# A change to a kernel

A Trainium2 kernel in raw Bass for eight cores. Each change is traced through the code before it is run; then its result is given, and at the end why.

## The inputs

From the reference program:

~~~python
kernel_name = 'mk_recurrent_d1_jaxref_1024_700f85'
~~~

The reference program's inputs, by name, type and shape, before any split over the cores:

~~~text
L0_attn_hidden_states: float32 [16, 2048, 1024]
L0_attn_Wq: float32 [1024, 1024]
L0_attn_Wk: float32 [1024, 1024]
L0_attn_Wv: float32 [1024, 1024]
L0_attn_Wc: float32 [1024, 1024]
L0_attn_terrace_mix: float32 [64]
L0_attn_index_decays: float32 [16, 64]
L0_attn_mega_decays: float32 [16]
L0_ffn_w_gate: int32 [3072, 1024]
L0_ffn_w_up: int32 [3072, 1024]
L0_ffn_w_down: int32 [1024, 3072]
~~~

## The kernel

This version passes the check below. Parts that the changes do not touch are left out, as marked.

~~~python
import numpy as np
import ml_dtypes
import concourse.bass as bass
import concourse.mybir as mybir
from concourse.bass_utils import run_bass_kernel_spmd
F32 = mybir.dt.float32
BF16 = mybir.dt.bfloat16
I32 = mybir.dt.int32
U8 = mybir.dt.uint8
AF = mybir.ActivationFunctionType
ALU = mybir.AluOpType
AXX = mybir.AxisListType.X
bf = ml_dtypes.bfloat16
NB, L, D, H, DH, SEG, R, NCH, FF = 2, 2048, 1024, 16, 64, 64, 32, 16, 3072
EPS_LN = 1e-5
EPS_W = 1e-5
NEG = -1e30
LN2 = 0.6931471805599453
C_TANH = 1.0 / 254.0
C_OUT = 0.5 / 127.0 ** 3
NHC = 24
PERM = [15 - j // 2 if j % 2 == 0 else j // 2 for j in range(16)]
POS = {c: j for j, c in enumerate(PERM)}
UNITS = [(0, 0, "W", 0, 0), (1, 1, "H", 15, 0), (2, 2, "H", 1, 0), (3, 0, "H", 15, 1), (4, 1, "H", 14, 0),
# ... lines 25 to 29 left out
UNIT_AT = {u[0]: u for u in UNITS}
PIECES = [u for u in UNITS if u[2] != "T"]
NPC = len(PIECES)
PIDX = {(k, c, a): x for x, (h, sl, k, c, a) in enumerate(PIECES)}
G_END = (PIDX[("H", 3, 0)] + 1, NPC)
CW = 576
PCS_END = ((15, 0), (15, 2), (14, 2), (6, 2))
E_OFF = {c: 64 * c * (c - 1) for c in range(16)}
E_LEN = 64 * 16 * 15
def piece_span(c, part):
    return (0, min(1024, 128 * c)) if part == 0 else (1024, 128 * c - 1024)
def vw_table():
    out = []
    for m in range(16):
        out.append((1, m, max(16, 2 * m + 1), 7 + m // 2, 9 + m // 2))
    for m in range(8):
        out.append((0, m, 0 if m == 0 else 2 * m + 1, 15 + m // 2, 20 + m // 4))
    return out
VW = vw_table()
NVW = len(VW)
NVB = 8
NWG = 4
SH = 12
HS_PCS = (26, 27, 2, 3)
HS_PCE, HS_W, HS_WE = 4, 5, 6
HS_KVE = (22, 17)
HS_Y = (23, 18)
HS_YE = (24, 19)
class Chain:
    def __init__(self, eng, sem):
        self.eng, self.sem, self.n = eng, sem, 0
        self.at = (sem, 0)
    def did(self, inst, sem=None, count=0):
        if sem is None:
            self.n += 1
            sem, count = self.sem, self.n
        inst.then_inc(sem, 1)
        self.at = (sem, count)
    def ready(self):
        self.after(self.at)
    def after(self, at):
        if at[1] > 0:
            self.eng.wait_ge(*at)
class K:
    def __init__(self):
        self.nc = nc = bass.Bass("TRN2", target_bir_lowering=False)
        self._declare_io()
        self._alloc_sbuf()
        self._alloc_psum()
        names = ["bar", "const", "su_a", "su_v", "su_p", "vself", "aself", "pself",
                 "wqkv", "wc", "cl0", "cl1", "cs0", "cs1",
                 "st", "mv", "rs", "lnx", "lntr", "lncp", "xns",
                 "qk", "qe", "ke", "kt", "kte", "ve", "sq0", "sq1", "skt0", "skt1", "sv0", "sv1", "sv2",
                 "S", "mx", "ex", "df", "fx", "C", "rt", "ews", "ewt", "ewe", "pcs", "pce", "w", "we",
                 "vw", "kv", "kve", "y", "ye", "yo0", "yo1",
                 "ld0", "ld1", "lt0", "lt1", "lk0", "lk1",
                 "gu", "th", "a", "dn", "wf", "t2", "g", "go0", "go1", "lw0", "lw1", "lw2", "lw3", "wd0", "wd1", "wd2", "wd3", "xb",
                 "fy0", "fy1", "s", "sx", "xo"]
        names += ["x%d" % i for i in range(8)] + ["fx%d" % i for i in range(4)] + ["fo%d" % i for i in range(4)]
        self.sem = {n: nc.alloc_semaphore("s_" + n) for n in names}
    def _declare_io(self):
        nc = self.nc
        t = lambda n, s, d, k: nc.dram_tensor(n, s, d, kind=k).ap()
        ei = "ExternalInput"
        self.x = t("x", [NB, L, D], F32, ei)
        self.wqT = t("wqT", [128, 8, D], F32, ei)
        self.wkT = t("wkT", [128, 8, D], F32, ei)
        self.wvT = t("wvT", [128, 8, D], F32, ei)
        self.wcT = t("wcT", [128, 8, D], F32, ei)
        self.wguT = t("wguT", [NHC, 128, 2048], I32, ei)
        self.wdT = t("wdT", [NHC, 128, D], I32, ei)
        self.tm_col = t("tm_col", [128, 1], F32, ei)
        self.tm_row = t("tm_row", [128, SEG], F32, ei)
        self.idec_c = t("idec_c", [128, H], F32, ei)
        self.idec_r = t("idec_r", [128, H * SEG], F32, ei)
        self.mdec_r = t("mdec_r", [128, H], F32, ei)
        self.c_id = t("c_id", [128, 128], BF16, ei)
        self.c_half = t("c_half", [128, 2], F32, ei)
        self.c_hm = t("c_hm", [128, SEG], BF16, ei)
        self.c_hu = t("c_hu", [128, 128], BF16, ei)
        self.c_wm0 = t("c_wm0", [128, 192], BF16, ei)
        self.c_wm = t("c_wm", [128, 192], BF16, ei)
        self.c_pw = t("c_pw", [128, 128], F32, ei)
        self.c_bd = t("c_bd", [128, 128], F32, ei)
        self.out = t("out", [NB, L, D], F32, "ExternalOutput")
        i = "Internal"
        self.scr_gu = t("scr_gu", [NHC, 128, 2048], BF16, i)
        self.scr_wd = t("scr_wd", [2, 128, NHC, 512], BF16, i)
        self.xnD = t("xnD", [NB, 4, 128, 8 * 512], BF16, i)
        self.qD = t("qD", [NB, 8, 128, L], BF16, i)
        self.qtD = t("qtD", [NB, 8, 128, L], BF16, i)
        self.kD = t("kD", [NB, 8, 128, L], BF16, i)
        self.ktD = t("ktD", [NB, 8, 128, NCH * 128], BF16, i)
        self.vD = t("vD", [NB, 8, 128, NCH * 128], BF16, i)
        self.yD = t("yD", [NB, 8, 128, L], BF16, i)
        self.gD = t("gD", [NB, L, D], BF16, i)
    def _alloc_sbuf(self):
        nc = self.nc
        A = lambda n, s, d: nc.alloc_sbuf_tensor(n, s, d).ap()
        self.id_sb = A("id_sb", [128, 128], BF16)
        self.half_sb = A("half_sb", [128, 2], F32)
        self.hm_sb = A("hm_sb", [128, SEG], BF16)
        self.hu_sb = A("hu_sb", [128, 128], BF16)
        self.wm0_sb = A("wm0_sb", [128, 192], BF16)
        self.wm_sb = A("wm_sb", [128, 192], BF16)
# ... lines 135 to 149 left out
        SIZE = 194 * 1024
# ... lines 151 to 153 left out
        self.at = 0
        def carve(n, dt):
            o = self.at // width[dt]
            self.at += n * width[dt]
            assert self.at <= SIZE, (self.at, SIZE)
            return views[dt][:, o:o + n]
        self.at = 0
# ... lines 161 to 175 left out
        self.at = 16 * 1024
# ... lines 177 to 184 left out
        self.at = (self.at + 63) // 64 * 64
        end_ln = self.at
        self.stag = [carve(3 * 2048, BF16) for _ in range(2)]
        self.at = end_ln - 8 * 4096 - 2 * 2048 - 512
        self.at = (16 + 48 + 32) * 1024
# ... lines 190 to 194 left out
        self.at = end_ln + 2 * 3 * 4096
        self.v_st = [carve(D, BF16) for _ in range(3)]
        self.at = 0
        self.qd = [carve(L, BF16) for _ in range(2)]
        self.kd = [carve(L, BF16) for _ in range(2)]
        self.qtd = [carve(L, BF16) for _ in range(2)]
        self.kt = [carve(L, BF16) for _ in range(2)]
# ... lines 202 to 219 left out
        self.at = 0
# ... lines 221 to 227 left out
    def _alloc_psum(self):
        nc = self.nc
        P = lambda n, s, d: nc.alloc_psum_tensor(n, s, d).ap()
        self.ps_s = P("ps_s", [128, 2048], F32)
        self.ps_xy = P("ps_xy", [128, 1024], F32)
        self.ps_pm = P("ps_pm", [128, 1024], F32)
        self.ps_x, self.ps_y = self.ps_xy[:, 0:512], self.ps_xy[:, 512:1024]
        self.ps_p, self.ps_m = self.ps_pm[:, 0:512], self.ps_pm[:, 512:1024]
        self.slot = [self.ps_s[:, 0:1024], self.ps_s[:, 1024:2048]]
        self.ps_mb = self.ps_m.bitcast(BF16)
        self.ps_pb = self.ps_p.bitcast(BF16)
        self.ring = (self.slot[0], self.slot[1], self.ps_p)
    def barrier(self, e, k):
        e.drain().then_inc(self.sem["bar"], 1)
        e.wait_ge(self.sem["bar"], 5 * (k + 1))
    def build(self):
        with self.nc.Block() as blk:
            @blk.tensor
            def _(t):
                self.pe_program(t)
            @blk.vector
            def _(v):
                self.dve_program(v)
            @blk.scalar
            def _(s):
                self.act_program(s)
            @blk.gpsimd
            def _(g):
                self.pool_program(g)
            @blk.sync
            def _(sy):
                self.sp_program(sy)
        return self.nc
    def wtile(self, kk):
        return (kk // 2) * 512 + (kk % 2) * 192
    def dup(self, t):
        return t.unsqueeze(2).broadcast_to([128, t.shape[1], 2])
# ... lines 265 to 279 left out
                    g.wait_ge(s["fo%d" % (lc % 4)], 16 * (4 * b + lc // 4))
                g.tensor_tensor(out=self.of[lc % 4], in0=self.tf[lc % 2], in1=self.xf[lc % 4],
                                op=ALU.add).then_inc(s["xo"], 1)
            self.barrier(g, 4 * b + 3)
    def pool_weights(self, g, b):
        s = self.sem
        if b == 0:
            g.memset(self.zero_sb, 0.0).then_inc(s["su_p"], 1)
            g.memset(self.Call, 0.0).then_inc(s["su_p"], 1)
        for dst, src in zip(self.wq_sb, (self.wqT, self.wkT, self.wvT)):
            g.dma_start(out=dst.rearrange("p (c m) -> p c m", c=8), in_=src).then_inc(s["wqkv"], 16)
        if b == 0:
            self.pool_cast(g, 0, 2)
        if b == 0:
            self.pool_cast(g, 2, 4)
        g.wait_ge(s["wqkv"], 48 * (b + 1))
    def pool_cast(self, g, i0, i1):
        s = self.sem
        for i in range(i0, i1):
            slot = i % 2
            if i >= 2:
                g.wait_ge(s["cs%d" % slot], 16 * self.cast_stores(i))
            stg = self.stag[slot]
            if i < 8:
                g.dma_start(out=stg.rearrange("p (u m) -> p u m", u=3),
                            in_=self.wguT[3 * i:3 * i + 3].rearrange("u p m -> p u m")
                            ).then_inc(s["cl%d" % slot], 16)
            else:
                j = i - 8
                g.dma_start(out=stg.rearrange("p (u m) -> p u m", u=6),
                            in_=self.wdT[6 * j:6 * j + 6].rearrange("u p m -> p u m")
                            ).then_inc(s["cl%d" % slot], 16)
    def pool_main(self, g, b):
        s = self.sem
        for par in range(2):
            g.memset(self.Ews[par], 0.0)
        g.memset(self.Ew, 0.0).then_inc(s["su_p"], 1)
        g.wait_ge(s["su_p"], 3 + b)
        for i in range(17):
            n = b * H + i
            for hs in range(32):
                if i < 16 and hs in (20, 22):
                    self.pool_ews(g, b, n, (hs - 20) // 2)
                if i > 0 and hs in (1, 3):
                    self.pool_ews(g, b, n - 1, 2 + hs // 2)
                if i == 16 and hs == 4:
                    g.wait_ge(s["pcs"], 4 * H * (b + 1))
                    g.dma_start(out=self.wc_sb.rearrange("p (c m) -> p c m", c=8),
                                in_=self.wcT).then_inc(s["wc"], 16)
                if i > 0 and hs in (HS_YE[1] + 1, HS_YE[0] + 1):
                    jp = 1 if hs == HS_YE[1] + 1 else 0
                    m = n - 1
                    hh = m % H
                    g.wait_ge(s["ye"], 2 * m + (1 if jp == 1 else 2))
                    for half in range(2):
                        t0 = 1024 * jp + 512 * half
                        g.dma_start(out=self.yD[b, hh // 2, 64 * (hh % 2):64 * (hh % 2) + 64, t0:t0 + 512],
                                    in_=self.y_st[jp][64 * half:64 * half + 64, :]).then_inc(s["yo%d" % jp], 16)
                self.pool_ffn(g, b, i, hs)
        for jp in range(2):
            g.wait_ge(s["yo%d" % jp], 32 * (b + 1) * H)
        for j in range(2):
            g.wait_ge(s["go%d" % j], 16 * 16 * (b + 1))
    def pool_ews(self, g, b, n, q):
        s = self.sem
        gq = 4 * n + q
        g.wait_ge(s["rt"], 2 * n + q // 2 + 1)
        if gq - 2 >= 4 * b * H:
            g.wait_ge(s["ewt"], gq - 1)
        g.tensor_tensor(
            out=self.Ews[q % 2].rearrange("p (c m) -> p c m", c=4)[:, :, 64:256],
            in0=self.Ew[:, 1024 * q:1024 * q + 1024].rearrange("p (c m) -> p c m", c=4)[:, :, 64:256],
            in1=self.rt[q // 2][:, 4 * (q % 2):4 * (q % 2) + 4].unsqueeze(2).broadcast_to([128, 4, 192]),
            op=ALU.mult).then_inc(s["ews"], 1)
    def pool_ffn(self, g, b, i, hs):
        s = self.sem
        o = self.dn_done(i, hs)
        if o is None:
            return
        blk = o // 8
        O = 32 * b + o
        tc, dh = o % 4, (o % 8) // 4
        t0 = 512 * blk + 128 * tc
        g.wait_ge(s["g"], O + 1)
        g.dma_start(out=self.gD[b, t0:t0 + 128, 512 * dh:512 * dh + 512],
                    in_=self.g_st[o % 2]).then_inc(s["go%d" % (o % 2)], 16)
    def ffn_part(self, p):
        if p < 0 or p >= 256:
            return ("no", 0, 0)
        blk, G, q = p // 64, (p // 16 % 4) * 4 + p % 16 // 4, p % 4
        if G < 12:
            return ("gu", blk * NHC + 2 * G + q // 2, q % 2)
        return ("dn", blk * 8 + 2 * (G - 12) + q // 2, q % 2)
    def dn_done(self, i, hs):
        kind, u, part = self.ffn_part(i * 16 + hs // 2 - 1 - SH)
        return u if hs % 2 == 0 and kind == "dn" and part == 1 else None
    def sp_program(self, sy):
        s = self.sem
        for dst, src in ((self.id_sb, self.c_id), (self.half_sb, self.c_half), (self.hm_sb, self.c_hm), (self.hu_sb, self.c_hu),
                         (self.wm0_sb, self.c_wm0), (self.wm_sb, self.c_wm), (self.tw_col, self.tm_col),
                         (self.tmr_sb, self.tm_row), (self.idc_sb, self.idec_c), (self.idr_sb, self.idec_r),
                         (self.mdr_sb, self.mdec_r), (self.pw_sb, self.c_pw), (self.bd_sb, self.c_bd)):
            sy.dma_start(out=dst, in_=src).then_inc(s["const"], 16)
        for b in range(NB):
# ... lines 384 to 397 left out
            for p in range(8):
                j = p % 2
                u = 8 * b + p
                sy.wait_ge(s["qe"], 2 * u + 2)
                sy.dma_start(out=self.qD[b, p], in_=self.q_st[j]).then_inc(s["sq%d" % j], 16)
                sy.dma_start(out=self.qtD[b, p], in_=self.qt_st[j]).then_inc(s["sq%d" % j], 16)
                sy.wait_ge(s["ke"], 2 * u + 2)
                sy.dma_start(out=self.kD[b, p], in_=self.k_st[j]).then_inc(s["sq%d" % j], 16)
                if p > 0:
                    self.sp_kt(sy, b, p - 1)
# ... lines 408 to 440 left out
    def v_count(self, b, n, j):
        return b * len(range(j, NCH, 3)) + len(range(j, n, 3))
    def cast_stores(self, i):
        return i // 2 + max(0, i // 2 - 4)
    def sp_xn(self, sy, b, q):
        s = self.sem
        sy.wait_ge(s["lncp"], b * NCH + 4 * q + 4)
        sy.dma_start(out=self.xnD[b, q].rearrange("p (c m) -> p c m", c=8),
                     in_=self.xn.rearrange("p (c m) -> p c m", c=8)[:, :, 512 * q:512 * q + 512]
                     ).then_inc(s["xns"], 16)
    def sp_kt(self, sy, b, p):
        s = self.sem
        sy.wait_ge(s["kte"], 8 * b + p + 1)
        sy.dma_start(out=self.ktD[b, p], in_=self.kt_st[p % 2]).then_inc(s["skt%d" % (p % 2)], 16)
# ... lines 455 to 464 left out
                for dh in range(2):
                    inst = sy.dma_start(
                        out=self.scr_wd[dh, :, 6 * j:6 * j + 6, :],
                        in_=self.stag[slot].rearrange("p (u m) -> p u m", u=6)[:, :, 512 * dh:512 * dh + 512])
                    inst.then_inc(s["cs%d" % slot], 16)
    def sp_main(self, sy, b):
        s = self.sem
        if b == 0:
            for j in range(2):
                sy.wait_ge(s["cs%d" % j], 16 * 8)
        self.sp_heads(sy, b, 0)
        self.sp_block(sy, b, 0)
        for u in range(NWG - 1):
            self.sp_gu(sy, b, u)
        for i in range(17):
            if i < 15:
                self.sp_heads(sy, b, i + 1)
            if i < 16:
                self.sp_qt(sy, b, i)
            for c in range(NCH):
                kind, u, part = self.ffn_part(16 * i + c - SH)
                if kind == "gu" and part == 0:
                    if u % NHC == 0 and u > 0:
                        self.sp_wd(sy, b, u // NHC, 0)
                    if u + NWG - 1 < 4 * NHC:
                        self.sp_gu(sy, b, u + NWG - 1)
                if kind == "gu" and part == 1 and u % NHC == NHC - 1 and u // NHC < 3:
                    self.sp_block(sy, b, u // NHC + 1, after=u)
                if kind == "dn" and u % 8 == 3 and part == 1:
                    self.sp_wd(sy, b, u // 8, 1)
    def sp_heads(self, sy, b, i):
        s = self.sem
        n = b * H + i
        j = i % 2
        if i >= 2:
            sy.wait_ge(s["S"], NPC * (n - 1))
        p, r0 = i // 2, 64 * (i % 2)
        for half in range(2):
            sy.dma_start(out=self.qd[j][64 * half:64 * half + 64, :],
                         in_=self.qD[b, p, r0:r0 + 64, :]).then_inc(s["ld%d" % j], 16)
            sy.dma_start(out=self.kd[j][64 * half:64 * half + 64, :],
                         in_=self.kD[b, p, r0:r0 + 64, :]).then_inc(s["ld%d" % j], 16)
    def sp_qt(self, sy, b, i):
        s = self.sem
        n = b * H + i
        j = i % 2
        p, r0 = i // 2, 64 * (i % 2)
        if i >= 2:
            sy.wait_ge(s["y"], 2 * (n - 1))
        for half in range(2):
            sy.dma_start(out=self.qtd[j][64 * half:64 * half + 64, :],
                         in_=self.qtD[b, p, r0:r0 + 64, :]).then_inc(s["lt%d" % j], 16)
        if i % 2 == 0:
            if i >= 4:
                sy.wait_ge(s["y"], 2 * (n - 2))
            sy.dma_start(out=self.kt[p % 2], in_=self.ktD[b, p]).then_inc(s["lk%d" % (p % 2)], 16)
            sy.dma_start(out=self.v[p % 2], in_=self.vD[b, p]).then_inc(s["lk%d" % (p % 2)], 16)
    def sp_gu(self, sy, b, u):
        s = self.sem
        U = 4 * NHC * b + u
        if U >= NWG:
            sy.wait_ge(s["gu"], 2 * (U - NWG + 1))
        sy.dma_start(out=self.wgu[U % NWG], in_=self.scr_gu[u % NHC]).then_inc(s["lw%d" % (U % NWG)], 16)
    def sp_block(self, sy, b, blk, after=None):
        s = self.sem
        if after is not None:
            sy.wait_ge(s["gu"], 2 * (4 * NHC * b + after + 1))
        sy.dma_start(out=self.xb, in_=self.xnD[b, blk]).then_inc(s["xb"], 16)
        if blk == 0:
            self.sp_wd(sy, b, 0, 0)
    def sp_wd(self, sy, b, blk, dh):
        s = self.sem
        B = 4 * b + blk
        for q in range(4):
            if dh == 0:
                if blk > 0 and q == 0:
                    sy.wait_ge(s["dn"], 8 * B)
            elif q < 3:
# ... lines 543 to 589 left out
                         scale=self.lnm[:, h:h + 1]).then_inc(s["su_a"], 1)
    def act_proj(self, a, b):
        s = self.sem
        for p in range(9):
            j = p % 2
            if p > 0:
                self.act_kt(a, b, p - 1)
            if p == 8:
                break
            u = 8 * b + p
            if p >= 2:
                a.wait_ge(s["sq%d" % j], 48 * (4 * b + p // 2))
            for half in range(2):
                gi = 48 * b + 4 * p + 2 + half
                a.wait_ge(s["qk"], gi + 1)
                a.activation(out=self.k_st[j][:, 1024 * half:1024 * half + 1024], in_=self.pair(gi),
                             func=AF.Copy).then_inc(s["ke"], 1)
        for lc in range(NCH):
            gi = 48 * b + 32 + lc
            a.wait_ge(s["qk"], gi + 1)
            if lc >= 3:
                a.wait_ge(s["sv%d" % (lc % 3)], 16 * self.v_count(b, lc, lc % 3))
            a.activation(out=self.v_st[lc % 3], in_=self.pair(gi), func=AF.Copy).then_inc(s["ve"], 1)
    def act_kt(self, a, b, p):
        s = self.sem
        j = p % 2
        a.wait_ge(s["kt"], 8 * b + p + 1)
        if p >= 2:
            a.wait_ge(s["skt%d" % j], 16 * (4 * b + p // 2))
        a.activation(out=self.kt_st[j][:, 0:1024], in_=self.ps_pb, func=AF.Copy)
        a.activation(out=self.kt_st[j][:, 1024:2048], in_=self.ps_mb, func=AF.Copy).then_inc(s["kte"], 1)
    def pair(self, gi):
        k = gi % 3
        return (self.slot[0], self.slot[1], self.ps_xy)[k]
    def act_main(self, a, b):
        s = self.sem
        a.wait_ge(s["su_p"], 3 + b)
        for i in range(17):
            n = b * H + i
            for hs in range(32):
                self.act_ffn(a, b, i, hs)
                if i < 16 and hs in (16, 30):
                    self.act_factor(a, n, hs // 30)
                if i > 0:
                    self.act_second(a, n - 1, hs)
                if hs not in UNIT_AT:
                    continue
                h, sl, kind, c, part = UNIT_AT[hs]
                if kind == "T":
                    if c < 2 and i < 16:
                        self.act_ewt(a, n, c)
                    if c >= 2 and i > 0:
                        self.act_ewt(a, n - 1, c)
                elif i < 16:
                    if kind == "W":
                        self.act_window(a, n, c, sl)
                    else:
                        self.act_piece(a, n, c, part, sl)
    def act_window(self, a, n, q, sl):
        s = self.sem
        hp = n % 2
        a.wait_ge(s["mx"], NPC * n + PIDX[("W", q, 0)] + 1)
        if n > 0:
            a.wait_ge(s["pcs"], 4 * (n - 1) + q + 1)
            a.wait_ge(s["ews"], 4 * (n - 1) + q + 1)
        for kk in range(4):
            j = 4 * q + kk
            o = self.wtile(kk)
            inst = a.activation(out=self.Ew[:, 256 * j + 64:256 * j + 256], in_=self.ring[sl][:, o:o + 192],
                                func=AF.Exp, bias=self.nm[hp][:, 32 + j:33 + j],
                                accum_out=self.acc[hp][:, 32 + j:33 + j])
        inst.then_inc(s["ex"], 1)
    def act_piece(self, a, n, c, part, sl):
        s = self.sem
        hp, j = n % 2, 16 * part + POS[c]
        m0, w = piece_span(c, part)
        e0 = E_OFF[c] + m0
        a.wait_ge(s["mx"], NPC * n + PIDX[("H", c, part)] + 1)
        a.activation(out=self.E[:, e0:e0 + w], in_=self.ring[sl][:, 0:w], func=AF.Exp,
                     bias=self.nm[hp][:, j:j + 1], accum_out=self.acc[hp][:, j:j + 1]).then_inc(s["ex"], 1)
    def act_factor(self, a, n, g):
        s = self.sem
        a.wait_ge(s["df"], 2 * n + g + 1)
        if n > 0:
            a.wait_ge(s["C"], 2 * (n - 1) + g + 1)
        a.activation(out=self.f[g], in_=self.diff[g], func=AF.Exp).then_inc(s["fx"], 1)
    def act_ewt(self, a, n, q):
        s = self.sem
        a.wait_ge(s["ewt"], 4 * n + q + 1)
        if n > 0:
            a.wait_ge(s["y"], 2 * n)
        a.activation(out=self.EwT[:, 768 * q:768 * q + 768], in_=self.ps_pb[:, 0:768],
                     func=AF.Copy).then_inc(s["ewe"], 1)
# ... lines 683 to 709 left out
    def act_ffn(self, a, b, i, hs):
        s = self.sem
        if hs % 2 == 0:
            kind, u, part = self.ffn_part(16 * i + hs // 2 - SH)
            if kind == "gu" and part == 1:
                U = 4 * NHC * b + u
# ... lines 716 to 720 left out
        if o is not None:
            O = 32 * b + o
# ... lines 723 to 727 left out
    def dve_program(self, v):
        ch = Chain(v, self.sem["vself"])
        self.dve_setup(v, ch)
        for b in range(NB):
            self.dve_ln(v, ch, b)
            self.barrier(v, 4 * b)
            self.dve_proj(v, ch, b)
            self.barrier(v, 4 * b + 1)
            self.dve_main(v, ch, b)
            self.barrier(v, 4 * b + 2)
            self.dve_out(v, ch, b)
            self.barrier(v, 4 * b + 3)
    def dve_setup(self, v, ch):
        s = self.sem
        def op(inst):
            ch.did(inst)
            ch.ready()
# ... lines 745 to 791 left out
                   s["mv"], 4 * b + q + 1)
            if q > 0:
                self.dve_xn(v, ch, b, q - 1)
            v.wait_ge(s["rs"], 4 * b + q + 1)
            ch.did(v.reciprocal(out=self.rstd[q % 2], in_=self.rstd[q % 2]))
            ch.ready()
            ch.did(v.scalar_tensor_tensor(out=self.nmr[q % 2].unsqueeze(2), in0=mvv[:, :, 0:1], scalar=-1.0,
                                          in1=self.rstd[q % 2].unsqueeze(2), op0=ALU.mult, op1=ALU.mult),
                   s["st"], 4 * b + q + 1)
        self.dve_xn(v, ch, b, 3)
    def dve_xn(self, v, ch, b, q):
        s = self.sem
        xnv = self.xn.rearrange("p (c m) -> p c m", c=8)
        for lc in range(4 * q, 4 * q + 4):
            it = b * NCH + lc
            v.wait_ge(s["lntr"], it + 1)
            ch.did(v.tensor_copy(out=xnv[:, :, lc * 128:lc * 128 + 128],
                                 in_=(self.ps_pb if lc % 2 == 0 else self.ps_mb)
                                 .rearrange("p (c m) -> p c m", c=8)), s["lncp"], it + 1)
    def dve_proj(self, v, ch, b):
        s = self.sem
        for p in range(8):
            j = p % 2
            if p >= 2:
                v.wait_ge(s["sq%d" % j], 48 * (4 * b + p // 2))
            for half in range(2):
                gi = 48 * b + 4 * p + half
                v.wait_ge(s["qk"], gi + 1)
                cols = slice(1024 * half, 1024 * half + 1024)
                ch.did(v.tensor_scalar_mul(out=self.q_st[j][:, cols], in0=self.pair(gi), scalar1=0.125))
                ch.did(v.tensor_tensor(out=self.qt_st[j][:, cols].rearrange("p (r l) -> p r l", l=SEG),
                                       in0=self.pair(gi).rearrange("p (r l) -> p r l", l=SEG),
                                       in1=self.omt.unsqueeze(1).broadcast_to([128, 16, SEG]), op=ALU.mult),
                       s["qe"], 16 * b + 2 * p + half + 1)
    def dve_main(self, v, ch, b):
        s = self.sem
        v.wait_ge(s["su_p"], 3 + b)
        for i in range(17):
            n = b * H + i
            m = n - 1
            for hs in range(32):
                self.dve_ffn(v, ch, b, i, hs)
                if i < 16:
                    if hs in (15, 29):
                        self.dve_nmin(v, ch, n, hs // 29)
                    if hs in (18, 31):
                        self.dve_facc(v, ch, n, hs // 31)
                    if hs == 19:
                        self.dve_rr(v, ch, n, 0)
                    if hs == 20:
                        self.dve_fr(v, ch, n, 0)
                if i > 0:
                    if hs == 0:
                        self.dve_rr(v, ch, m, 1)
                    if hs == 1:
                        self.dve_C(v, ch, m, 1)
                if i < 16 and hs in UNIT_AT:
                    h, sl, kind, c, part = UNIT_AT[hs]
                    if kind == "W":
                        self.dve_window(v, ch, n, c, sl)
                    if kind == "H":
                        self.dve_piece(v, ch, n, c, part, sl)
                if i < 16:
                    if hs in (15, 29):
                        self.dve_diff(v, ch, n, hs // 29)
                    if hs in (18, 31):
                        self.dve_Z(v, ch, n, hs // 31)
                    if hs == 19:
                        self.dve_rt(v, ch, n, 0)
                    if hs == 20:
                        self.dve_C(v, ch, n, 0)
                if i > 0:
                    if hs == 0:
                        self.dve_fr(v, ch, m, 1)
                        self.dve_rt(v, ch, m, 1)
                    self.dve_vw(v, ch, m, hs)
    def dve_window(self, v, ch, n, q, sl):
        s = self.sem
        x = PIDX[("W", q, 0)]
        v.wait_ge(s["S"], NPC * n + x + 1)
        ps = self.ring[sl].rearrange("p (k m) -> p k m", k=2)[:, :, 0:384].rearrange("p k (j m) -> p k j m", j=2)
        ch.did(v.tensor_reduce(out=self.nm[n % 2][:, 32 + 4 * q:36 + 4 * q].rearrange("p (k j) -> p k j", k=2),
                               in_=ps, axis=AXX, op=ALU.max, negate=True), s["mx"], NPC * n + x + 1)
        self.at_max = ch.at
    def dve_piece(self, v, ch, n, c, part, sl):
        s = self.sem
        x = PIDX[("H", c, part)]
        j = 16 * part + POS[c]
        m0, w = piece_span(c, part)
        v.wait_ge(s["S"], NPC * n + x + 1)
        ch.did(v.tensor_reduce(out=self.nm[n % 2][:, j:j + 1], in_=self.ring[sl][:, 0:w], axis=AXX, op=ALU.max,
                               negate=True), s["mx"], NPC * n + x + 1)
        self.at_max = ch.at
    def group(self, t, g, k):
        return t.rearrange("p (t j) -> p t j", j=16)[:, 0:k, 8 * g:8 * g + 8]
    def dve_nmin(self, v, ch, n, g):
        ch.after(self.at_max)
        ch.did(v.tensor_reduce(out=self.nmin, in_=self.group(self.nm[n % 2], g, 3).rearrange("p t j -> p j t"),
                               axis=AXX, op=ALU.min))
        self.at_nmin = ch.at
    def dve_diff(self, v, ch, n, g):
        s = self.sem
        ch.after(self.at_nmin)
        if n > 0:
            v.wait_ge(s["fx"], 2 * (n - 1) + g + 1)
        ch.did(v.tensor_tensor(out=self.diff[g].rearrange("p (t j) -> p t j", t=3),
                               in0=self.nmin.unsqueeze(1).broadcast_to([128, 3, 8]),
                               in1=self.group(self.nm[n % 2], g, 3), op=ALU.subtract), s["df"], 2 * n + g + 1)
    def dve_facc(self, v, ch, n, g):
        s = self.sem
        v.wait_ge(s["fx"], 2 * n + g + 1)
        v.wait_ge(s["ex"], NPC * n + G_END[g])
        ch.did(v.tensor_tensor(out=self.facc.rearrange("p (t j) -> p t j", t=3),
                               in0=self.f[g].rearrange("p (t j) -> p t j", t=3),
                               in1=self.group(self.acc[n % 2], g, 3), op=ALU.mult))
        self.at_facc = ch.at
    def dve_Z(self, v, ch, n, g):
        ch.after(self.at_facc)
        ch.did(v.reduce_sum(out=self.acc[n % 2][:, 48 + 8 * g:56 + 8 * g],
                            in_=self.facc.rearrange("p (t j) -> p j t", t=3), axis=AXX))
        self.at_Z = ch.at
    def dve_rr(self, v, ch, n, g):
        ch.after(self.at_Z)
        ch.did(v.reciprocal(out=self.rr.rearrange("p (t j) -> p t j", t=2),
                            in_=self.acc[n % 2].rearrange("p (t j) -> p t j", t=4)[:, 2:4, 8 * g:8 * g + 8]))
        self.at_rr = ch.at
    def dve_rt(self, v, ch, n, g):
        s = self.sem
        ch.after(self.at_rr)
        if n > 0:
            v.wait_ge(s["ews"], 4 * (n - 1) + 2 * g + 2)
        ch.did(v.tensor_scalar_mul(out=self.rt[g], in0=self.rr[:, 0:8], scalar1=self.tw_col), s["rt"], 2 * n + g + 1)
    def dve_fr(self, v, ch, n, g):
        ch.after(self.at_rr)
        ch.did(v.tensor_tensor(out=self.fr.rearrange("p (t j) -> p t j", t=3),
                               in0=self.f[g].rearrange("p (t j) -> p t j", t=3),
                               in1=self.rr[:, 8:16].unsqueeze(1).broadcast_to([128, 3, 8]), op=ALU.mult))
        self.at_fr = ch.at
# ... lines 930 to 949 left out
        for k, (jp, M, lo, at, on_pe) in enumerate(VW):
# ... lines 951 to 967 left out
    def dve_ffn(self, v, ch, b, i, hs):
        s = self.sem
        p = i * 16 + hs // 2 - SH
        if hs % 2 == 1:
            kind, u, part = self.ffn_part(p)
            if kind == "gu" and part == 1:
                U = 4 * NHC * b + u
# ... lines 975 to 978 left out
        if hs % 2 == 0:
            kind, u, part = self.ffn_part(p - 1)
            if kind == "gu" and part == 1:
                U = 4 * NHC * b + u
# ... lines 983 to 989 left out
        if o is not None:
            O = 32 * b + o
# ... lines 992 to 997 left out
    def dve_out(self, v, ch, b):
        s = self.sem
        for lc in range(NCH):
            it = b * NCH + lc
            v.wait_ge(s["s"], it + 1)
            v.wait_ge(s["fx%d" % (lc % 4)], 32 * (4 * b + lc // 4 + 1))
            if lc >= 2:
                v.wait_ge(s["xo"], it - 1)
            ch.did(v.scalar_tensor_tensor(out=self.tf[lc % 2], in0=self.pair4(lc), scalar=0.5 * C_OUT, in1=self.gf[lc % 4],
                                          op0=ALU.mult, op1=ALU.mult), s["sx"], it + 1)
    def pair4(self, lc):
        return (self.slot[0], self.slot[1], self.ps_xy, self.ps_pm)[lc % 4]
    def pe_program(self, t):
        s = self.sem
        t.wait_ge(s["const"], 16 * 13)
        for b in range(NB):
            for lc in range(NCH):
# ... lines 1015 to 1019 left out
                for dc in range(8):
                    mm = t.matmul(bank[:, dc * 128:dc * 128 + 128], self.xt[lc % 2][:, dc * 128:dc * 128 + 128],
                                  self.id_sb, start=True, stop=True, is_transpose=True)
                mm.then_inc(s["lntr"], 1)
            self.barrier(t, 4 * b)
            self.pe_proj(t, b)
# ... lines 1026 to 1029 left out
            for lc in range(NCH):
# ... lines 1031 to 1036 left out
                for oh in range(2):
                    for jc in range(8):
                        mm = t.matmul(self.pair4(lc)[:, 512 * oh:512 * oh + 512],
                                      self.yf[q % 2][:, 512 * jc + 128 * (lc % 4):512 * jc + 128 * (lc % 4) + 128],
                                      self.wc_sb[:, D * jc + 512 * oh:D * jc + 512 * oh + 512],
                                      start=jc == 0, stop=jc == 7)
                mm.then_inc(s["s"], 1)
            self.barrier(t, 4 * b + 3)
    def proj_freed(self, t, b, gi):
        s = self.sem
        p, k = gi // 4, gi % 4
        if gi >= 32:
            t.wait_ge(s["ve"], b * NCH + gi - 31)
        elif k < 2:
            t.wait_ge(s["qe"], 16 * b + 2 * p + k + 1)
        else:
            t.wait_ge(s["ke"], 16 * b + 2 * p + k - 1)
    def pe_proj(self, t, b):
        s = self.sem
        t.wait_ge(s["wqkv"], 48 * (b + 1))
        for gi in range(48):
            if gi >= 3:
                self.proj_freed(t, b, gi - 3)
            ps = self.pair(48 * b + gi)
            if gi < 32:
                p, j, half = gi // 4, (gi % 4) // 2, gi % 2
                for dc in range(8):
                    for k in range(2):
                        c0 = dc * L + 1024 * half + 512 * k
                        mm = t.matmul(ps[:, 512 * k:512 * k + 512],
                                      self.wq_sb[j][:, dc * D + 128 * p:dc * D + 128 * p + 128],
                                      self.xn[:, c0:c0 + 512], start=dc == 0, stop=dc == 7)
            else:
                lc = gi - 32
                for dc in range(8):
                    for k in range(2):
                        mm = t.matmul(ps[:, 512 * k:512 * k + 512],
                                      self.xn[:, dc * L + 128 * lc:dc * L + 128 * lc + 128],
                                      self.wq_sb[2][:, dc * D + 512 * k:dc * D + 512 * k + 512],
                                      start=dc == 0, stop=dc == 7)
            mm.then_inc(s["qk"], 1)
            if gi % 4 == 0 and 4 <= gi <= 32:
                p = gi // 4 - 1
                t.wait_ge(s["ke"], 16 * b + 2 * p + 2)
                if p > 0:
                    t.wait_ge(s["kte"], 8 * b + p)
                for lc in range(NCH):
                    bank = self.ps_pb if lc < 8 else self.ps_mb
                    mm = t.matmul(bank[:, (lc % 8) * 128:(lc % 8) * 128 + 128],
                                  self.k_st[p % 2][:, 128 * lc:128 * lc + 128], self.id_sb,
                                  start=True, stop=True, is_transpose=True)
                mm.then_inc(s["kt"], 1)
    def pe_main(self, t, b):
        s = self.sem
        for i in range(17):
            n = b * H + i
            for hs in range(32):
                if i < 16 and hs == 0:
                    t.wait_ge(s["ld%d" % (i % 2)], 64 * (8 * b + i // 2 + 1))
                if hs in UNIT_AT:
                    h, sl, kind, c, part = UNIT_AT[hs]
                    if kind == "T":
                        if c < 2 and i < 16:
                            self.pe_ewt(t, n, c)
                        if c >= 2 and i > 0:
                            self.pe_ewt(t, n - 1, c)
                    elif i < 16:
                        self.slot_free(t, n, hs)
                        if kind == "W":
                            self.pe_window(t, n, c, sl)
                        else:
                            self.pe_piece(t, n, c, part, sl)
                if i < 16 and hs in HS_PCS[0:2]:
                    self.pe_pcs(t, n, HS_PCS.index(hs))
                if i > 0 and hs in HS_PCS[2:4]:
                    self.pe_pcs(t, n - 1, HS_PCS.index(hs))
                if i > 0:
                    self.pe_second(t, b, n - 1, hs)
                self.pe_ffn(t, b, i, hs)
    def slot_free(self, t, n, hs):
        s = self.sem
        x = UNITS.index(UNIT_AT[hs])
        sl = UNITS[x][1]
        before = [u for u in UNITS[:x] if u[1] == sl]
        nb = n
        if not before:
            before, nb = [u for u in UNITS if u[1] == sl], n - 1
        h, sl, kind, c, part = before[-1]
        if kind == "T":
            k = 4 * (nb if c < 2 else nb - 1) + c + 1
            if k > 0:
                t.wait_ge(s["ewe"], k)
        elif nb >= 0:
            t.wait_ge(s["ex"], NPC * nb + PIDX[(kind, c, part)] + 1)
    def pe_window(self, t, n, q, sl):
        s = self.sem
        ps = self.ring[sl]
        qd, kd = self.qd[n % 2], self.kd[n % 2]
        for kk in (0, 2, 1, 3):
            c = PERM[4 * q + kk]
            o = self.wtile(kk)
            rb = 64 * (kk // 2)
            qc = qd[rb:rb + 64, 128 * c:128 * c + 128]
            if c == 0:
                t.matmul(ps[:, o:o + 64], qc, kd[rb:rb + 64, 0:64], start=kk % 2 == 0, stop=False)
                t.matmul(ps[:, o + 64:o + 192], qc, kd[rb:rb + 64, 0:128], start=False, stop=False)
            else:
                t.matmul(ps[:, o:o + 192], qc, kd[rb:rb + 64, 128 * c - 64:128 * c + 128], start=kk % 2 == 0,
                         stop=False)
        for kk in range(4):
            o = self.wtile(kk)
            mm = t.matmul(ps[:, o:o + 192], self.id_sb, (self.wm0_sb if PERM[4 * q + kk] == 0 else self.wm_sb),
                          start=False, stop=kk % 2 == 1)
        mm.then_inc(s["S"], 1)
    def pe_piece(self, t, n, c, part, sl):
        s = self.sem
        m0, w = piece_span(c, part)
        ps = self.ring[sl]
        qd, kd = self.qd[n % 2], self.kd[n % 2]
        masked = m0 + w == 128 * c
        for k in range((w + 511) // 512):
            rb = 64 * k
            e = min(512, w - 512 * k)
            mm = t.matmul(ps[:, 512 * k:512 * k + e], qd[rb:rb + 64, 128 * c:128 * c + 128],
                          kd[rb:rb + 64, m0 + 512 * k:m0 + 512 * k + e], start=True,
                          stop=not (masked and 512 * k + e == w))
        if masked:
            rb = 64 * ((w - 1) // 512)
            mm = t.matmul(ps[:, w - 64:w], self.hu_sb[rb:rb + 64, :], self.hm_sb[rb:rb + 64, :], start=False, stop=True)
        mm.then_inc(s["S"], 1)
    def pe_pcs(self, t, n, q):
        s = self.sem
        t.wait_ge(s["C"], 2 * n + q // 2 + 1)
        if q == 0:
            if n % H > 0:
                t.wait_ge(s["ye"], 2 * n)
            t.matmul(self.ps_m, self.zero_sb, self.T4[:, 0:512], start=True, stop=False)
        for pos in range(4 * q, 4 * q + 4):
            for part, buf, m0, m1, off in self.pcs_tiles(pos):
                m = m0
                while m < m1:
                    j = m // 512
                    e = min(m1, 512 * (j + 1))
                    mm = t.matmul(self.ps_m[32 * j:32 * j + 32, m - 512 * j:e - 512 * j],
                                  self.Call[:, CW * part + 32 * pos:CW * part + 32 * pos + 32],
                                  buf[:, off + m:off + e], start=False,
                                  stop=(pos, part) == PCS_END[j], tile_position=(0, 32 * j))
                    m = e
        mm.then_inc(s["pcs"], 1)
    def pcs_tiles(self, pos):
        c = PERM[pos]
        out = []
        if c > 0:
            out.append((0, self.E, 0, min(1024, 128 * c), E_OFF[c]))
        if c > 8:
            out.append((1, self.E, 1024, 128 * c, E_OFF[c]))
        out.append((2, self.Ew, max(0, 128 * c - 64), 128 * c + 128, 256 * pos + 128 - 128 * c))
        return out
    def pe_ewt(self, t, n, q):
        s = self.sem
        t.wait_ge(s["ews"], 4 * n + q + 1)
        x = [u[2:4] for u in UNITS].index(("T", q))
        h, sl, kind, c, part = [u for u in UNITS[:x] if u[1] == 2][-1]
        if q < 2:
            t.wait_ge(s["ex"], NPC * n + PIDX[(kind, c, part)] + 1)
# ... lines 1202 to 1205 left out
        src = self.Ews[q % 2]
        for kk in range(4):
            t.matmul(self.ps_pb[:, 192 * kk:192 * kk + 64], src[0:64, 256 * kk:256 * kk + 128],
                     self.id_sb[0:64, 0:64], start=True, stop=True, is_transpose=True)
        for kk in range(4):
            mm = t.matmul(self.ps_pb[:, 192 * kk + 64:192 * kk + 192], src[:, 256 * kk + 128:256 * kk + 256],
                          self.id_sb, start=True, stop=True, is_transpose=True)
        mm.then_inc(s["ewt"], 1)
    def pe_second(self, t, b, m, hs):
        s = self.sem
# ... lines 1216 to 1218 left out
        if hs == HS_W:
            t.wait_ge(s["pce"], m + 1)
            for mc in range(4):
                mm = t.matmul(self.ps_m[:, 128 * mc:128 * mc + 128], self.pcs_sb[:, 128 * mc:128 * mc + 128],
                              self.T4[:, 128 * h:128 * h + 128], start=True, stop=True)
            mm.then_inc(s["w"], 1)
        for k, (jp, M, lo, at, on_pe) in enumerate(VW):
            if on_pe != hs:
# ... lines 1227 to 1236 left out
            if lo < b0 + 8:
                mm = t.matmul(self.ps_m[0:64, 64 * (lo - b0):512], kt, self.vwb[n % NVB][:, 64 * (lo - b0):512],
                              start=M == 0, stop=M == 8 * jp + 3)
            l1 = max(lo, b0 + 8)
            mm = t.matmul(self.ps_m[64:128, 64 * (l1 - b0 - 8):512], kt, self.vwb[n % NVB][:, 64 * (l1 - b0):1024],
                          start=M == 0, stop=M == 8 * jp + 7, tile_position=(0, 64))
            mm.then_inc(s["kv"], 1)
        for jp in range(2):
            if hs == HS_Y[jp]:
                self.pe_y(t, b, m, jp)
    def pe_y(self, t, b, m, jp):
# ... lines 1248 to 1258 left out
        for rr in range(8):
            for half in range(2):
                r = 16 * jp + 8 * half + rr
                rb = 64 * half
                t.matmul(self.ps_m[rb:rb + 64, 64 * rr:64 * rr + 64], self.kv_sb[jp][rb:rb + 64, 64 * rr:64 * rr + 64],
                         self.qtd[m % 2][rb:rb + 64, 64 * r:64 * r + 64], start=rr == 0, stop=False,
                         tile_position=(rb, rb))
        for kk in range(4):
            for half in range(2):
                c = 8 * jp + 4 * half + kk
                o = 192 * POS[c]
                rb = 64 * half
                if c > 0:
                    t.matmul(self.ps_m[rb:rb + 64, 128 * kk:128 * kk + 64], v[:, 128 * (c - 1) + vo:128 * (c - 1) + vo + 64],
                             ew[:, o:o + 64], start=False, stop=False, tile_position=(0, rb))
                mm = t.matmul(self.ps_m[rb:rb + 64, 128 * kk:128 * kk + 128], v[:, 128 * c + vo:128 * c + vo + 64],
                              ew[:, o + 64:o + 192], start=False, stop=kk == 3, tile_position=(0, rb))
        mm.then_inc(s["y"], 1)
    def pe_ffn(self, t, b, i, hs):
        s = self.sem
        kind, u, part = self.ffn_part(16 * i + hs // 2 - SH)
        half = hs % 2
        if kind == "no":
            return
        if kind == "gu":
            U = 4 * NHC * b + u
            uu, blk = u % NHC, u // NHC
            if half == 0:
                if part == 0:
                    t.wait_ge(s["lw%d" % (U % NWG)], 16 * (U // NWG + 1))
# ... lines 1289 to 1292 left out
                elif U > 0:
                    t.wait_ge(s["a"], 2 * U - 1 + part)
            ps = self.ps_x if part == 0 else self.ps_y
            for dc in range(4 * half, 4 * half + 4):
                mm = t.matmul(ps, self.wgu[U % NWG][:, 1024 * part + 128 * dc:1024 * part + 128 * dc + 128],
                              self.xb[:, 512 * dc:512 * dc + 512], start=dc == 0, stop=dc == 7)
            if half == 1:
                mm.then_inc(s["gu"], 1)
            return
        O = 32 * b + u
        o, blk = u % 8, u // 8
        tc, dh = o % 4, o // 4
        ps = self.ps_x if o % 2 == 0 else self.ps_y
        q = 2 * part + half
        if q == 0:
            if o < 2:
# ... lines 1309 to 1313 left out
        for hc in range(6 * q, 6 * q + 6):
            mm = t.matmul(ps, self.h[:, 512 * hc + 128 * tc:512 * hc + 128 * tc + 128],
                          self.wd[:, 512 * hc:512 * hc + 512], start=hc == 0, stop=hc == 23)
        if q == 3:
            mm.then_inc(s["dn"], 1)
        elif o == 3:
            mm.then_inc(s["wf"], 1)
def _consts():
    i = np.arange(128)
# ... lines 1323 to 1331 left out
    same = i[:, None] // 32 == i[None, :] // 32
    r0, r1 = i[:, None] % 32, i[None, :] % 32
    below = same & (r0 < r1)
    c_pw = np.where(below, r1 - 1 - r0, 0).astype(np.float32)
    half = np.stack([i < 64, i >= 64], axis=1).astype(np.float32)
    return dict(c_id=np.eye(128, dtype=bf), c_half=half, c_hm=c_hm.astype(bf), c_hu=c_hu.astype(bf), c_wm0=c_wm0.astype(bf),
                c_wm=c_wm.astype(bf), c_pw=c_pw, c_bd=below.astype(np.float32))
def _tiles(w):
    n_out, n_in = w.shape
    return np.ascontiguousarray(w.reshape(n_out, n_in // 128, 128).transpose(2, 1, 0))
# ... lines 1342 to 1364 left out
~~~

## The check

Each version is built for the chip and then run in the instruction-level simulator with its race detector on. The run must end, and the outputs must be finite and agree with the reference within bounds. A version can fail by a data race, a semaphore race, a deadlock, NaN or inf, wrong values, a read of memory that it has not written, or a refusal by the build. The simulator fills memory that was never written with NaN and refuses most reads of bytes that still belong to an earlier tile.

## Change 1, to the kernel above

~~~diff
--- before.py
+++ after.py
@@ -82,7 +82,7 @@
                  "qk", "qe", "ke", "kt", "kte", "ve", "sq0", "sq1", "skt0", "skt1", "sv0", "sv1", "sv2",
                  "S", "mx", "ex", "df", "fx", "C", "rt", "ews", "ewt", "ewe", "pcs", "pce", "w", "we",
                  "vw", "kv", "kve", "y", "ye", "yo0", "yo1",
-                 "ld0", "ld1", "lt0", "lt1", "lk0", "lk1",
+                 "ld0", "ld1", "lp0", "lp1", "lt0", "lt1", "lk0", "lk1",
                  "gu", "th", "a", "dn", "wf", "t2", "g", "go0", "go1", "lw0", "lw1", "lw2", "lw3", "wd0", "wd1", "wd2", "wd3", "xb",
                  "fy0", "fy1", "s", "sx", "xo"]
         names += ["x%d" % i for i in range(8)] + ["fx%d" % i for i in range(4)] + ["fo%d" % i for i in range(4)]
@@ -314,7 +314,10 @@
         for par in range(2):
             g.memset(self.Ews[par], 0.0)
         g.memset(self.Ew, 0.0).then_inc(s["su_p"], 1)
-        g.wait_ge(s["su_p"], 3 + b)
+        g.wait_ge(s["su_p"], 3 + 3 * b)
+        for j in range(2):
+            g.memset(self.qd[j][64 - 64 * j:128 - 64 * j, :], 0.0).then_inc(s["su_p"], 1)
+        g.wait_ge(s["su_p"], 5 + 3 * b)
         for i in range(17):
             n = b * H + i
             for hs in range(32):
@@ -498,12 +501,11 @@
         j = i % 2
         if i >= 2:
             sy.wait_ge(s["S"], NPC * (n - 1))
-        p, r0 = i // 2, 64 * (i % 2)
-        for half in range(2):
-            sy.dma_start(out=self.qd[j][64 * half:64 * half + 64, :],
-                         in_=self.qD[b, p, r0:r0 + 64, :]).then_inc(s["ld%d" % j], 16)
-            sy.dma_start(out=self.kd[j][64 * half:64 * half + 64, :],
-                         in_=self.kD[b, p, r0:r0 + 64, :]).then_inc(s["ld%d" % j], 16)
+        p = i // 2
+        sy.dma_start(out=self.qd[j][64 * j:64 * j + 64, :],
+                     in_=self.qD[b, p, 64 * j:64 * j + 64, :]).then_inc(s["ld%d" % j], 16)
+        if j == 0:
+            sy.dma_start(out=self.kd[p % 2], in_=self.kD[b, p]).then_inc(s["lp%d" % (p % 2)], 16)
     def sp_qt(self, sy, b, i):
         s = self.sem
         n = b * H + i
@@ -623,7 +625,7 @@
         return (self.slot[0], self.slot[1], self.ps_xy)[k]
     def act_main(self, a, b):
         s = self.sem
-        a.wait_ge(s["su_p"], 3 + b)
+        a.wait_ge(s["su_p"], 3 + 3 * b)
         for i in range(17):
             n = b * H + i
             for hs in range(32):
@@ -825,7 +827,7 @@
                        s["qe"], 16 * b + 2 * p + half + 1)
     def dve_main(self, v, ch, b):
         s = self.sem
-        v.wait_ge(s["su_p"], 3 + b)
+        v.wait_ge(s["su_p"], 3 + 3 * b)
         for i in range(17):
             n = b * H + i
             m = n - 1
@@ -1088,11 +1090,13 @@
                 mm.then_inc(s["kt"], 1)
     def pe_main(self, t, b):
         s = self.sem
+        t.wait_ge(s["su_p"], 5 + 3 * b)
         for i in range(17):
             n = b * H + i
             for hs in range(32):
                 if i < 16 and hs == 0:
-                    t.wait_ge(s["ld%d" % (i % 2)], 64 * (8 * b + i // 2 + 1))
+                    t.wait_ge(s["ld%d" % (i % 2)], 16 * (8 * b + i // 2 + 1))
+                    t.wait_ge(s["lp%d" % (i // 2 % 2)], 16 * (4 * b + i // 4 + 1))
                 if hs in UNIT_AT:
                     h, sl, kind, c, part = UNIT_AT[hs]
                     if kind == "T":
@@ -1131,18 +1135,16 @@
     def pe_window(self, t, n, q, sl):
         s = self.sem
         ps = self.ring[sl]
-        qd, kd = self.qd[n % 2], self.kd[n % 2]
-        for kk in (0, 2, 1, 3):
+        qd, kd = self.qd[n % 2], self.kd[n // 2 % 2]
+        for kk in range(4):
             c = PERM[4 * q + kk]
             o = self.wtile(kk)
-            rb = 64 * (kk // 2)
-            qc = qd[rb:rb + 64, 128 * c:128 * c + 128]
+            qc = qd[:, 128 * c:128 * c + 128]
             if c == 0:
-                t.matmul(ps[:, o:o + 64], qc, kd[rb:rb + 64, 0:64], start=kk % 2 == 0, stop=False)
-                t.matmul(ps[:, o + 64:o + 192], qc, kd[rb:rb + 64, 0:128], start=False, stop=False)
+                t.matmul(ps[:, o:o + 64], qc, kd[:, 0:64], start=kk % 2 == 0, stop=False)
+                t.matmul(ps[:, o + 64:o + 192], qc, kd[:, 0:128], start=False, stop=False)
             else:
-                t.matmul(ps[:, o:o + 192], qc, kd[rb:rb + 64, 128 * c - 64:128 * c + 128], start=kk % 2 == 0,
-                         stop=False)
+                t.matmul(ps[:, o:o + 192], qc, kd[:, 128 * c - 64:128 * c + 128], start=kk % 2 == 0, stop=False)
         for kk in range(4):
             o = self.wtile(kk)
             mm = t.matmul(ps[:, o:o + 192], self.id_sb, (self.wm0_sb if PERM[4 * q + kk] == 0 else self.wm_sb),
@@ -1152,17 +1154,15 @@
         s = self.sem
         m0, w = piece_span(c, part)
         ps = self.ring[sl]
-        qd, kd = self.qd[n % 2], self.kd[n % 2]
+        qd, kd = self.qd[n % 2], self.kd[n // 2 % 2]
         masked = m0 + w == 128 * c
         for k in range((w + 511) // 512):
-            rb = 64 * k
             e = min(512, w - 512 * k)
-            mm = t.matmul(ps[:, 512 * k:512 * k + e], qd[rb:rb + 64, 128 * c:128 * c + 128],
-                          kd[rb:rb + 64, m0 + 512 * k:m0 + 512 * k + e], start=True,
+            mm = t.matmul(ps[:, 512 * k:512 * k + e], qd[:, 128 * c:128 * c + 128],
+                          kd[:, m0 + 512 * k:m0 + 512 * k + e], start=True,
                           stop=not (masked and 512 * k + e == w))
         if masked:
-            rb = 64 * ((w - 1) // 512)
-            mm = t.matmul(ps[:, w - 64:w], self.hu_sb[rb:rb + 64, :], self.hm_sb[rb:rb + 64, :], start=False, stop=True)
+            mm = t.matmul(ps[:, w - 64:w], self.hu_sb, self.hm_sb, start=False, stop=True)
         mm.then_inc(s["S"], 1)
     def pe_pcs(self, t, n, q):
         s = self.sem
~~~

### Trace

1. The diff, hunk by hunk.
 - Names: `lp0`, `lp1` are added to the semaphore list.
 - `pool_main`: the self wait becomes `3 + 3 * b`; two memsets on half of each `qd[j]` each increment `su_p`; then a wait for `5 + 3 * b`.
 - `sp_heads`: one DMA of 64 rows into `qd[j]`; on even heads one 128-row DMA into `kd[p % 2]` on `lp`.
 - `act_main`, `dve_main`: `su_p` threshold `3 + 3 * b`.
 - `pe_main`: a new `su_p` wait, `ld` in units of 16, and an `lp` wait.
 - `pe_window`: kk order 0,1,2,3, K = 128, `kd[n // 2 % 2]`.
 - `pe_piece`: K = 128, and the mask matmul takes all 128 rows of `hu_sb` and `hm_sb`.

2. Semaphore budget. The list holds 86 names with the two new ones, plus 8 `x`, 4 `fx` and 4 `fo`, giving 102. The Trainium skill gives 256 per core. The new names are reached as `"lp%d" % (p % 2)` and `"lp%d" % (i // 2 % 2)`, both 0 or 1.

3. `su_p` by hand. With b = 0, `pool_weights` gives 1 and 2 (`zero_sb`, `Call`), `Ew` gives 3, and the two `qd` memsets give 4 and 5. With b = 1, the first two are skipped, `Ew` gives 6, and the memsets give 7 and 8. Thresholds: 3 and 6 for Pool, ACT and DVE; 5 and 8 for Pool and PE. Could ACT in b = 1 pass at 6 on a `qd` increment? No: those of b = 0 stop at 5, and Pool waited for 5 before its main loop. Could 4 or 5 arrive ahead of `Ew`? Pool stops at `g.wait_ge(s["su_p"], 3 + 3 * b)` before issuing them, so threshold 3 means exactly the three memsets. PE at 5 needs both `qd` memsets whichever finishes first. Some lines of `pe_program` and `pool_program` are left out; no other `su_p` wait is printed.

4. Can the new PE wait hang? `t.wait_ge(s["su_p"], 5 + 3 * b)` depends on three groups of Pool memsets, none of which waits for PE's main phase. Pool's own waits there are only on its own `su_p`. No cycle arises.

5. Who owns each row of `qd`? For j = 0, the memset slice `64 - 64*j : 128 - 64*j` is rows 64..127 and the DMA writes rows 0..63. For j = 1 the memset takes 0..63 and the DMA 64..127. The writers touch disjoint partitions, so SP's first `sp_heads` may overlap the memsets freely. Later heads write the same DMA half again, leaving the zero half intact through the batch. All 128 rows are thus written before PE reads: zeros by `su_p`, data by `ld`.

6. What else uses the bytes of `qd`? It is carved from offset 0, 4 KiB each; with `kd` that is 16 KiB. `_alloc_sbuf` is partly left out, so the overlays there are not all visible; `stag`, whose stores may outlast the projection, starts at `end_ln`, above 16 KiB. If `wc_sb` lies there, its DMA at i = 16, hs = 4 follows `g.wait_ge(s["pcs"], 4 * H * (b + 1))`. PE issues the final pcs increments after all pieces of head 15, and matmuls complete in program order per the Trainium skill, so every `qd` and `kd` read is over. Pool also saw its own memsets complete. In batch 1 the zeros are laid down anew, after the barriers. Pool's call order in `pool_program` is left out, but the printed barrier scheme has all five engines at each count.

7. `ld` counts. One DMA of 16 per head, alternating semaphore. At b = 0: i = 0 needs `ld0` 16, i = 1 needs `ld1` 16, i = 2 needs `ld0` 32, i = 15 needs `ld1` 16*8 = 128. At b = 1, i = 0 needs 16*9 = 144. Each matches the DMA of that head. Can two DMAs on one `ld` be in flight? For `i >= 2` the load of head n waits `S >= NPC * (n - 1)`, meaning heads up to n-2 are finished, and head n-2 began only after PE waited for its `ld`; the first two loads of batch 0 have no DMA before them on their `ld`, and those of batch 1 come after the barriers. No mixing is possible.

8. `lp` counts and reuse of `kd`. Pair p uses buffer p % 2; four pairs per buffer per batch. At i = 0: `lp0` 16. i = 2: `lp1` 16. i = 4: `lp0` 32. i = 7: `lp1` 32. i = 15: `lp1` 16*4 = 64. b = 1, i = 0: 16*5 = 80. All agree. Does the pair-2 load overwrite pair 0 too early? `sp_heads` for i = 4 waits S ≥ NPC*3, so heads 0, 1 and 2 are done, whereas `kd[0]` served heads 0 and 1. For i = 14 it waits for heads up to 12; `kd[1]` was last used by heads 10 and 11. Safe. An odd head finds its pair already loaded. On the read side n = 16b + i, so `n // 2 % 2` equals p % 2 because 8b is even. SP keeps its call order and the same S wait, so no new stall appears.

9. Values of the K = 128 product. For j = 0, rows 0..63 hold head 2p in both `qd` and `kd`, and rows 64..127 of `qd` are zero against the finite `kd` of head 2p+1. For j = 1 the roles swap, with `qD[b, p, 64:128]` on rows 64..127. The other head contributes exactly 0. The shape `kD[b, p]` is [128, L], the shape of `kd`.

10. PSUM in the window. `wtile` gives 0, 192, 512, 704: kk 0 and 1 in one bank, 2 and 3 in the next. `start` on kk 0 clears the first bank's bits, kk 1 finds its columns clear and overwrites; kk 2 and 3 do likewise. c = 0 is PERM[1], kk = 1 with q = 0: `start` is False for both its matmuls, their columns 192..255 and 256..383 are disjoint and clear. The mask matmuls then accumulate. The new order keeps each bank's start first, and full-height matmuls no longer mix row tiles.

11. The mask of `pe_piece`. Previously rows 0..63 or 64..127 served alone, chosen by `(w - 1) // 512`. Does taking both double it? For w = 128 (c = 1) the first half was used; for w = 1024 (c = 8) the second, so each half already had to give the full mask, and the sum is two masks. The exact contents in `_consts` are left out. With an additive mask of 0 and `NEG = -1e30`, the sum is 0 and -2e30: finite in fp32, far below any score, and exp yields 0 either way. Unmasked elements still add 0, so maxima and sums are unchanged. Columns w-64..w lie in the last bank just written by the k loop, whose bits are set, so the add is an add.

12. Operand legality. Memset starts at partition 64 or 0 in SBUF, bf16, on GpSimd; matmuls use K = 128, M = 128, N ≤ 512 in one bank. With w = 1024, k = 0 and 1 fill columns 0..511 and 512..1023 of separate banks.

13. Weighing. No count, buffer or operand disagrees. The riskiest new access is PE's read of the never-DMAed half of `qd`, closed by `t.wait_ge(s["su_p"], 5 + 3 * b)`; next is the doubled mask, which should be harmless for a 0/-1e30 mask. The forecast is a pass, with residual doubt in the hidden constants and overlays.

Verdict before the run: it passes the check (chance of passing: 92 in 100).

### Result

The version passed the check. It also gave the right result on a Trainium2 chip.

## Why change 1 passed

A near version failed with a data race:

~~~text
RaceCondition: Serialization hazard (Pool instruction with Q7 core 4 writing SBUF partitions 64-79 then Pool instruction with Q7 core 0 writing SBUF partitions 64-79): the earlier instruction is Pool instruction #23 and engine Pool is only synchronized with Pool instructions through #21 when the current instruction issues; two Q7 cores both reading, or both writing, the same 16 SBUF partitions at the same time can corrupt data and hang the Pool engine (seen on trn2 hardware). Make the Pool engine wait for the earlier instruction's completion before it issues the current one.
Earlier instruction:
[cut]
~~~

From that version to this one:

~~~diff
--- before.py
+++ after.py
@@ -314,8 +314,9 @@
         for par in range(2):
             g.memset(self.Ews[par], 0.0)
+        g.memset(self.Ew, 0.0).then_inc(s["su_p"], 1)
+        g.wait_ge(s["su_p"], 3 + 3 * b)
         for j in range(2):
-            g.memset(self.qd[j][64 - 64 * j:128 - 64 * j, :], 0.0)
-        g.memset(self.Ew, 0.0).then_inc(s["su_p"], 1)
-        g.wait_ge(s["su_p"], 3 + b)
+            g.memset(self.qd[j][64 - 64 * j:128 - 64 * j, :], 0.0).then_inc(s["su_p"], 1)
+        g.wait_ge(s["su_p"], 5 + 3 * b)
         for i in range(17):
             n = b * H + i
@@ -625,5 +626,5 @@
     def act_main(self, a, b):
         s = self.sem
-        a.wait_ge(s["su_p"], 3 + b)
+        a.wait_ge(s["su_p"], 3 + 3 * b)
         for i in range(17):
             n = b * H + i
@@ -827,5 +828,5 @@
     def dve_main(self, v, ch, b):
         s = self.sem
-        v.wait_ge(s["su_p"], 3 + b)
+        v.wait_ge(s["su_p"], 3 + 3 * b)
         for i in range(17):
             n = b * H + i
@@ -1090,5 +1091,5 @@
     def pe_main(self, t, b):
         s = self.sem
-        t.wait_ge(s["su_p"], 3 + b)
+        t.wait_ge(s["su_p"], 5 + 3 * b)
         for i in range(17):
             n = b * H + i
~~~

The change could most easily have broken in the half-height `qd[0]` memset on Pool. A Pool instruction's Q7 cores are counted from its operand's start partition, so a full-height memset has core 4 writing 64-79, while `qd[0][64:128]` has core 0 writing them. The Trainium skill states that consecutive Pool instructions are not a barrier between cores; that two cores writing the same 16 partitions is a hazard comes from the message.

In the near version the `qd` memsets directly followed the full-height `Ews` memsets with no wait. Its message names core 4, then core 0, on 64-79. Of the printed Pool writes only the `qd[0]` memset has core 0 on 64-79, so it is the later one; the earlier is likely the second `Ews` memset.

In the passing version, `g.memset(self.Ew, 0.0).then_inc(s["su_p"], 1)` and `g.wait_ge(s["su_p"], 3 + 3 * b)` stand before them. Each core works in order, so a finished `Ew` implies finished `Ews`. The two `qd` memsets touch disjoint partitions. `g.wait_ge(s["su_p"], 5 + 3 * b)` then holds back the full-height `pool_ews`, where core 4 again takes 64-79; `pool_ews` also waits for `rt`, which follows PE's wait at the same count. The starting kernel had no half-height memset here. Dropping only the second wait was not run.

The trace in hindsight. The decisive lines appear in step 3, which counts both waits correctly (3 and 5, then 6 and 8), but as counting and completeness only. Step 12 notes "Memset starts at partition 64 or 0" without asking which Q7 core writes which partitions, and step 13 ranks PE's read of the zero half as riskiest; the Pool hazard was never raised. Step 6 rested on left-out `_alloc_sbuf` and `pool_program` lines, step 11 on left-out `_consts`. The pass in the simulator and the right result on the chip settle that the overlays and the doubled mask did no harm in these runs.

To carry over. When a GpSimd compute instruction on a partial partition range that starts above 0 is added beside full-height ones, map the Q7 cores from each operand's start partition, and look for a completion wait both before it and after it wherever two cores write the same 16 partitions.
